# A change to a kernel

A Trainium2 kernel in Tile for eight cores. Each change is traced through the code before it is run; then its result is given, and at the end why.

## The inputs

From the reference program:

~~~python
kernel_name = 'mk_conv_preact_d1_conv_nchw768_a461b6'
_drawn_inputs = setup_float32
def setup_float32(seed: int = 0):
    np.random.seed(seed)
    _w = jnp.asarray
    def _rec_inputs():
        import jax
        import jax.numpy as jnp
        _gk = jax.random.key(0)
        x = -0.0001538 + 1 * jax.random.normal(jax.random.fold_in(_gk, 1), (8, 768, 32, 32), jnp.float32)
        return x
    x = _rec_inputs()
    def _L0_conv_setup():
        import jax, jax.numpy as jnp
        import numpy as np
        HEADS = 12
        key = jax.random.key(0)
        ks = jax.random.split(key, 5)
        B, C, H, W = (8, 768, 32, 32)
        s = 1.0 / np.sqrt(C)
        x = jax.random.normal(ks[0], (B, C, H, W), dtype=jnp.float32)
        Wq = jax.random.normal(ks[1], (C, C), dtype=jnp.float32) * s
        Wk = jax.random.normal(ks[2], (C, C), dtype=jnp.float32) * s
        Wv = jax.random.normal(ks[3], (C, C), dtype=jnp.float32) * s
        Wp = jax.random.normal(ks[4], (C, C), dtype=jnp.float32) * s
        return {'x': x, 'Wq': Wq, 'Wk': Wk, 'Wv': Wv, 'Wp': Wp}
    _L0_conv_all = _L0_conv_setup()
    _L0_conv_in = {k: v for k, v in _L0_conv_all.items() if k in ('Wq', 'Wk', 'Wv', 'Wp', )}
    del _L0_conv_all
    return {
        "x": x,
        "L0_conv_Wq": _L0_conv_in["Wq"],
        "L0_conv_Wk": _L0_conv_in["Wk"],
        "L0_conv_Wv": _L0_conv_in["Wv"],
        "L0_conv_Wp": _L0_conv_in["Wp"],
    }
def setup_float32(seed=0):
    import zlib
    import numpy as np
    out = dict(_drawn_inputs(seed))
    spreads = {}
    factors = {}
    for name, (base, spread) in spreads.items():
        noise = np.random.default_rng([zlib.crc32(name.encode()), seed]).standard_normal(out[name].shape)
        drawn = base * np.exp(spread * noise) if base else spread * noise
        out[name] = jnp.asarray(drawn.astype(out[name].dtype))
    for name, factor in factors.items():
        out[name] = (out[name] * factor).astype(out[name].dtype)
    return out
def setup_inputs():
    return {k: jnp.asarray(v).astype(jnp.bfloat16) for k, v in setup_float32(0).items()}
~~~

## The kernel

This version passes the check below.

~~~python
import ml_dtypes
import numpy as np
import concourse.bass as bass
import concourse.tile as tile
from concourse import mybir
from concourse.kernels.custom_comms.operand import get_peer_info
from concourse.libnrt import PhysicalAddress
from concourse.replica_groups import logical_to_physical_core_id
BF = mybir.dt.bfloat16
F32 = mybir.dt.float32
AF = mybir.ActivationFunctionType
ALU = mybir.AluOpType
ENG = mybir.EngineType
CHUNKS = [(0, 768), (768, 256)]
JP = 1
def input_shard_spec():
    return {"x": (("core_a", "core_b", "hbm"), None, None, None)}
def kernel(tc, ins, outs):
    nc = tc.nc
    xd = ins["x"].rearrange("o (p j) h w -> p (o j) (h w)", j=6)
    outd = outs[0].rearrange("b (p j) h w -> p b j (h w)", j=6)
    wd = {k: ins["L0_conv_W" + k] for k in "qkvp"}
    ident_d = nc.inline_tensor(np.eye(128).astype(ml_dtypes.bfloat16), name="ident_c")
    grp = np.kron(np.eye(32), np.full((4, 4), 1.0 / 24)).astype(np.float32)
    grp_d = nc.inline_tensor(grp, name="grp_c")
    from contextlib import ExitStack
    es = ExitStack()
    pers = es.enter_context(tc.sbuf_pool(name="pers", bufs=1))
    psS = es.enter_context(tc.psum_pool(name="psS", bufs=2))
    psV = es.enter_context(tc.psum_pool(name="psV", bufs=1))
    psM = es.enter_context(tc.psum_pool(name="psM", bufs=2))
    ptp = es.enter_context(tc.sbuf_pool(name="ptp", bufs=6))
    atp = es.enter_context(tc.sbuf_pool(name="atp", bufs=3))
    early = ExitStack()
    ep = early.enter_context(tc.sbuf_pool(name="early", bufs=1))
    x = pers.tile([128, 6, 1024], BF, name="x")
    ident = pers.tile([128, 128], BF, name="ident")
    G = pers.tile([128, 128], F32, name="G")
    kT = pers.tile([128, 6, 1024], BF, name="kT")
    qT = pers.tile([128, 6, 1024], BF, name="qT")
    V = pers.tile([128, 8, 12, 65], BF, name="V")
    aT = pers.tile([128, 6, 1024], BF, name="aT")
    WpT = pers.tile([128, 6, 768], BF, name="WpT")
    xn = ep.tile([128, 6, 1024], BF, name="xn")
    WT = {k: ep.tile([128, 6, 768], BF, name="WT" + k) for k in "qkv"}
    Wn = {k: ep.tile([128, 24, 192], BF, name="Wn" + k) for k in "kqvp"}
    def load_w(k, c0, c1, eng):
        for P in range(4):
            if k == "p":
                src = wd[k].rearrange("(C k) (ci P i) -> P k C ci i", k=32, P=4, i=32)[P]
                for ci in range(6):
                    eng.dma_start(out=Wn[k][32 * P : 32 * P + 32, c0:c1, 32 * ci : 32 * ci + 32], in_=src[:, c0:c1, ci, :])
            else:
                src = wd[k].rearrange("(C k) (P e) -> P k C e", k=32, P=4)[P]
                eng.dma_start(out=Wn[k][32 * P : 32 * P + 32, c0:c1, :], in_=src[:, c0:c1, :])
    Wf = {k: ep.tile([128, 768], BF, name="Wf" + k) for k in "kq"}
    nc.sync.dma_start(out=ident[:], in_=ident_d[:, :])
    for j in range(6):
        nc.sync.dma_start(out=x[:, j, :], in_=xd[:, j, :])
    for k in "kq":
        nc.sync.dma_start(out=Wf[k][:], in_=wd[k][0:128, :])
    nc.sync.dma_start(out=G[:], in_=grp_d[:, :])
    load_w("v", 0, 12, nc.sync)
    load_w("k", 4, 24, nc.sync)
    load_w("q", 4, 24, nc.sync)
    load_w("v", 12, 24, nc.sync)
    load_w("p", 0, 24, nc.sync)
    nc.gpsimd.memset(V[:, :, :, 64:65], 1.0)
    epst = pers.tile([128, 1], F32, name="epst")
    nc.gpsimd.memset(epst[:], 1e-5)
    warm = pers.tile([128, 1], F32, name="warm")
    nc.scalar.activation(warm[:], epst[:], AF.Sqrt)
    def wt_unit(k, t):
        def go():
            if k == "p":
                src = Wn[k][:, 4 * t : 4 * t + 4, :].rearrange("p C (j i) -> p j C i", j=6)
                dst = WpT
            else:
                src = Wn[k][:, 4 * t : 4 * t + 4, :].rearrange("p C (i j) -> p j C i", j=6)
                dst = WT[k]
            for j in range(6):
                nc.vector.transpose(dst[:, j, 128 * t : 128 * t + 128], src[:, j])
        return go
    DT, AT = (0, 2, 4, 5), (1, 3)
    st = pers.tile([128, 8, 6], F32, name="st")
    sa = pers.tile([128, 4], F32, name="sa")
    junk = ep.tile([128, 1024], BF, name="junk")
    for i, j in enumerate(DT):
        for h in range(2):
            nc.vector.bn_stats(st[:, 2 * i + h, :], x[:, j, 512 * h : 512 * h + 512])
    for i, j in enumerate(AT):
        nc.scalar.activation(junk[:], x[:, j, :], AF.Copy, accum_out=sa[:, i : i + 1])
        nc.scalar.activation(junk[:], x[:, j, :], AF.Square, accum_out=sa[:, 2 + i : 3 + i])
    for k in "kq":
        pm = psM.tile([128, 6, 128], BF, name="mt")
        for j in range(6):
            nc.tensor.transpose(pm[:, j, :], Wf[k][:, j:768:6], ident[:])
        nc.scalar.activation(WT[k][:, :, 0:128], pm[:], AF.Copy)
    sb = pers.tile([128, 2], F32, name="sb")
    nc.vector.tensor_reduce(sb[:], sa[:].rearrange("p (s i) -> p s i", i=2), axis=mybir.AxisListType.X, op=ALU.add)
    nc.vector.tensor_scalar(sb[:], sb[:], 1.0 / 1024, None, op0=ALU.mult)
    mv = pers.tile([128, 2], F32, name="mv")
    nc.vector.bn_aggr(mv[:], st[:])
    m2 = pers.tile([128, 2], F32, name="m2")
    nc.vector.scalar_tensor_tensor(mv[:, 1:2], mv[:, 0:1], mv[:, 0:1], mv[:, 1:2], op0=ALU.mult, op1=ALU.add)
    nc.vector.scalar_tensor_tensor(m2[:], mv[:], 4.0, sb[:], op0=ALU.mult, op1=ALU.add)
    gps = psV.tile([128, 2], F32, name="pv0")
    nc.tensor.matmul(gps[:], G[:], m2[:], start=True, stop=True)
    gs = pers.tile([128, 2], F32, name="gs")
    nc.vector.tensor_copy(gs[:], gps[:])
    nvar = pers.tile([128, 1], F32, name="nvar")
    nc.vector.scalar_tensor_tensor(nvar[:], gs[:, 0:1], gs[:, 0:1], gs[:, 1:2], op0=ALU.mult, op1=ALU.subtract)
    sd = pers.tile([128, 1], F32, name="sd")
    nc.scalar.activation(sd[:], nvar[:], AF.Sqrt, bias=epst[:], scale=-1.0)
    rstd = pers.tile([128, 1], F32, name="rstd")
    nc.vector.reciprocal(rstd[:], sd[:])
    nmr = pers.tile([128, 1], F32, name="nmr")
    nc.vector.scalar_tensor_tensor(nmr[:], gs[:, 0:1], -1.0, rstd[:], op0=ALU.mult, op1=ALU.mult)
    for j in range(6):
        if j in (2, 5):
            nc.scalar.activation(xn[:, j, :], x[:, j, :], AF.Identity, bias=nmr[:], scale=rstd[:])
        else:
            nc.vector.tensor_scalar(xn[:, j, :], x[:, j, :], gs[:, 0:1], rstd[:], op0=ALU.subtract, op1=ALU.mult)
    nc.scalar.activation(warm[:], epst[:], AF.Exp)
    def qk_unit(k, dst, pair, n0, w):
        def go():
            pm = psM.tile([128, w], F32, name="mt")
            for j in range(6):
                nc.tensor.matmul(pm[:], WT[k][:, j, pair * 128 : pair * 128 + 128], xn[:, j, n0 : n0 + w], start=j == 0, stop=j == 5)
            nc.vector.tensor_copy(dst[:, pair, n0 : n0 + w], pm[:])
        return go
    def v_unit(half, mt):
        def go():
            pm = psM.tile([128, 6, 64], F32, name="mt")
            for j in range(6):
                nc.tensor.matmul(pm[:], xn[:, j, mt * 128 : mt * 128 + 128], WT["v"][:, j, half * 384 : half * 384 + 384], start=j == 0, stop=j == 5)
            nc.vector.tensor_copy(V[:, mt, half * 6 : half * 6 + 6, 0:64], pm[:])
        return go
    macros = []
    for c, (n0, w) in enumerate(CHUNKS):
        nbs = w // 128
        for pair in range(6):
            blocks = [(mt, nb) for mt in range(8) for nb in range(nbs)]
            slots = [blocks[i : i + 4] for i in range(0, len(blocks), 4)]
            for i in range(0, len(slots), 2):
                macros.append((c, pair, slots[i : i + 2], i == 0, i + 2 >= len(slots)))
    first = {}
    last = {}
    fmt = {}
    for i, (c, pair, sl, _, _) in enumerate(macros):
        for q in sl:
            for mt, nb in q:
                fmt.setdefault((c, pair, mt), i)
    for i, (c, pair, _, _, _) in enumerate(macros):
        first.setdefault((c, pair), i)
        last[(c, pair)] = i
    fillers = []
    def add(dl, ea, cost, fn):
        fillers.append((dl, len(fillers), ea, cost, fn))
    for t in range(3):
        add(0.05, 0, 0, wt_unit("v", t))
    for t in range(3, 6):
        add(first[(0, 3)] - 3, 0, 0, wt_unit("v", t))
    for t in range(1, 6):
        add(first[(0, t)] - 2, 0, 0, wt_unit("k", t))
        add(first[(0, t)] - 2, 0, 0, wt_unit("q", t))
    for mt in range(8):
        add(fmt[(0, 0, mt)] + 1, 0, 1180, v_unit(0, mt))
    for mt in range(8):
        add(fmt[(0, 3, mt)] + 1, 0, 1180, v_unit(1, mt))
    for pair in range(6):
        f = first[(0, pair)]
        if pair:
            add(f, 0, 1580, qk_unit("k", kT, pair, 0, 512))
            add(f, 0, 1580, qk_unit("q", qT, pair, 0, 512))
            add(f, 0, 1580, qk_unit("q", qT, pair, 512, 512))
        add(fmt[(0, pair, 4)], 0, 1580, qk_unit("k", kT, pair, 512, 512))
    fillers = fillers
    late = []
    attn = {}
    def tr_unit(c, pair):
        n0, w = CHUNKS[c]
        nbs = w // 128
        def go():
            pm = psM.tile([128, w], BF, name="mt")
            for nb in range(nbs):
                nc.tensor.transpose(pm[:, nb * 128 : nb * 128 + 128], attn[(c, pair)][:, nb, :], ident[:])
            nc.vector.tensor_copy(aT[:, pair, n0 : n0 + w], pm[:])
        return go
    for c, (n0, w) in enumerate(CHUNKS):
        for pair in range(6):
            e = last[(c, pair)] + 2
            add(e + 0.5, e, 66 * w / 128, tr_unit(c, pair))
    for t in range(6):
        add(first[(1, 0)] - 14 + 2 * t, 12, 0, wt_unit("p", t))
    state = {}
    def S_mms(k):
        c, pair, slots, _, _ = macros[k]
        n0, w = CHUNKS[c]
        for si, sl in enumerate(slots):
            sp = psS.tile([128, 2, 512], F32, name="S")
            runs = []
            for i, (mt, nb) in enumerate(sl):
                if runs and runs[-1][0] == mt:
                    runs[-1][3] += 1
                else:
                    runs.append([mt, nb, i, 1])
            for mt, nb, i, cnt in runs:
                for h in range(2):
                    r = slice(64 * h, 64 * h + 64)
                    nc.tensor.matmul(
                        sp[:, h, i * 128 : (i + cnt) * 128],
                        kT[r, pair, mt * 128 : mt * 128 + 128],
                        qT[r, pair, n0 + nb * 128 : n0 + (nb + cnt) * 128],
                        start=True, stop=True,
                    )
            pt = ptp.tile([128, 2, 512], BF, name="PT")
            nc.scalar.activation(pt[:], sp[:], AF.Exp, scale=0.125)
            state[(k, si)] = pt
    pvt = {}
    def PV_mms(k):
        c, pair, slots, isf, isl = macros[k]
        n0, w = CHUNKS[c]
        nbs = w // 128
        if isf:
            pvt[0] = psV.tile([128, nbs, 65], F32, name="pv0")
            pvt[1] = psV.tile([128, nbs, 65], F32, name="pv1")
        for si, sl in enumerate(slots):
            pt = state.pop((k, si))
            for i, (mt, nb) in enumerate(sl):
                for h in range(2):
                    nc.tensor.matmul(
                        pvt[h][:, nb, :],
                        pt[:, h, i * 128 : i * 128 + 128],
                        V[:, mt, 2 * pair + h, :],
                        start=(mt == 0 and nb == 0), stop=(mt == 7 and nb == nbs - 1),
                        skip_group_check=True,
                    )
        if isl:
            at = atp.tile([128, nbs, 128], BF, name="attn")
            for h in range(2):
                rc = atp.tile([128, nbs, 1], F32, name="rc%d" % h)
                nc.vector.reciprocal(rc[:], pvt[h][:, :, 64:65])
                nc.vector.tensor_tensor(at[:, :, 64 * h : 64 * h + 64], pvt[h][:, :, 0:64], rc[:].to_broadcast([128, nbs, 64]), op=ALU.mult)
            attn[(c, pair)] = at
    def run_fillers(k, force=False):
        pass
    opened = {}
    def proj_unit(c, j, n0, w, ot, jj, off):
        def go():
            pm = psM.tile([128, w], F32, name="mt")
            for ci in range(6):
                nc.tensor.matmul(pm[:], WpT[:, ci, j : 768 : 6], aT[:, ci, n0 : n0 + w], start=ci == 0, stop=ci == 5)
            nc.vector.tensor_tensor(ot[:, jj, off : off + w], pm[:], x[:, j, n0 : n0 + w], op=ALU.add)
        return go
    ms = tc.manual_schedule(engines={ENG.PE, ENG.Activation})
    ms.__enter__()
    pk = psM.tile([128, 512], F32, name="mt")
    pq = psM.tile([128, 512], F32, name="mt")
    for j in (0, 1, 2, 3, 4, 5):
        nc.tensor.matmul(pk[:], WT["k"][:, j, 0:128], xn[:, j, 0:512], start=j == 0, stop=j == 5)
        nc.tensor.matmul(pq[:], WT["q"][:, j, 0:128], xn[:, j, 0:512], start=j == 0, stop=j == 5)
    nc.vector.tensor_copy(kT[:, 0, 0:512], pk[:])
    nc.scalar.activation(qT[:, 0, 0:512], pq[:], AF.Copy)
    qk_unit("q", qT, 0, 512, 512)()
    NM = len(macros)
    order = sorted(fillers)
    total = sum(f[3] for f in order)
    nph1 = first[(1, 0)]
    done_cost = 0.0
    def pump(k, lim, budget):
        used = 0.0
        while order:
            f = None
            for g in order:
                if g[2] <= k:
                    f = g
                    break
            if f is None:
                break
            if f[0] > lim and used >= budget:
                break
            order.remove(f)
            f[4]()
            used += f[3]
        return used
    ph1_cost = sum(f[3] for f in order if f[0] < nph1 + 1)
    for k in range(nph1):
        if k > 0:
            pass
        S_mms(k)
        if k > 0:
            PV_mms(k - 1)
        rem = sum(f[3] for f in order if f[0] < nph1)
        pump(k, k + 1, rem / (nph1 - k))
    pump(nph1, nph1, 0)
    early.close()
    lp = es.enter_context(tc.sbuf_pool(name="late", bufs=1))
    otp = es.enter_context(tc.sbuf_pool(name="otp", bufs=1))
    pieces = []
    for c, (n0, w) in enumerate(CHUNKS):
        for j0 in range(0, 6, JP):
            rv = lp.tile([128, 7, JP * w], BF, name="rv_%d_%d" % (c, j0))
            ot = otp.tile([128, JP, w], BF, name="ot_%d_%d" % (c, j0))
            pieces.append((c, j0, rv, ot))
    def add_proj(c):
        n0, w = CHUNKS[c]
        e = last[(c, 5)] + 2
        for c2, j0, rv, ot in pieces:
            if c2 != c:
                continue
            for jj in range(JP):
                for o in range(0, w, 512):
                    ww = min(512, w - o)
                    order.append((NM + 1, 10000 + len(order), e, 6 * ww * 0.513, proj_unit(c, j0 + jj, n0 + o, ww, ot, jj, o)))
    add_proj(0)
    order.sort()
    for k in range(nph1, NM):
        S_mms(k)
        PV_mms(k - 1)
        rem = sum(f[3] for f in order if f[2] < NM)
        pump(k, k + 1, rem / (NM - k))
    PV_mms(NM - 1)
    pump(NM + 10, NM + 10, 0)
    add_proj(1)
    pump(NM + 10, NM + 10, 0)
    ms.__exit__(None, None, None)
    with tc.collective(replica_groups=[list(range(8))], shared_outs=[p[2][:] for p in pieces], sems=len(pieces)) as cc:
        for arm in tc.SwitchCoreId([ENG.Pool, ENG.SP], n=128):
            r = arm.logical % 8
            base = arm.logical - r
            pas = [PhysicalAddress.from_phys(logical_to_physical_core_id(base + i, arm.node_id_4), node_id=arm.node_id_4) for i in range(8)]
            if r == 0:
                cc.wait_entry_barrier(synchronizes=[p[2][:] for p in pieces])
                infos = [get_peer_info(pas[i], pas[0]) for i in range(1, 8)]
                tot = sum(bin(i.peer_dma_mask).count("1") for i in infos)
                for i, (c, j0, rv, ot) in enumerate(pieces):
                    n0, w = CHUNKS[c]
                    for jj in range(JP):
                        nc.sync.dma_start(out=outd[:, 0, j0 + jj, n0 : n0 + w], in_=ot[:, jj, :])
                    cc.wait_inc(cc.sems[i], tot, acquire=[rv[:]])
                    for jj in range(JP):
                        nc.sync.dma_start(out=outd[:, 1:8, j0 + jj, n0 : n0 + w], in_=rv[:, :, jj * w : (jj + 1) * w])
            else:
                pi = get_peer_info(pas[r], pas[0])
                for i, (c, j0, rv, ot) in enumerate(pieces):
                    cc.remote_dma(rv[:, r - 1, :], ot[:].rearrange("p j n -> p (j n)"), remote_sem=cc.sems[i], pid=pi.peer_pid, routing_id=pi.peer_routing_id, dma_engine_mask=pi.peer_dma_mask)
    es.close()
~~~

## The check

Each version is built for the chip and then run in the instruction-level simulator with its race detector on. The run must end, and the outputs must be finite and agree with the reference within bounds. A version can fail by a data race, a semaphore race, a deadlock, NaN or inf, wrong values, a read of memory that it has not written, or a refusal by the build. The simulator fills memory that was never written with NaN and refuses most reads of bytes that still belong to an earlier tile. Tile gives a tile its slot at its first write; tiles of one tag take their slots in the order in which the code first writes them, while other ready work may be reordered; a deadlock over slots is found when the kernel is built. The race detector takes semaphore waits and drains, with what follows from them, as order. Queue order serves between TensorE's matmuls and transposes, except in the row-tile case below; on another engine it does not order a compute instruction's write after an earlier compute instruction's read, whatever the distance. It also counts as data races, when nothing orders them, two engines on one PSUM bank and 32-partition quadrant, reads included; two matmuls from different row tiles of one tiling mode into one bank and quadrant; and two Pool instructions in which different Q7 cores both read or both write the same 16 partitions, the cores being counted from each operand's start partition. A wait on an engine's compute instruction covers its earlier compute instructions. Most reads of SBUF or PSUM bytes last written under another tensor's name are refused, padding included.

## Change 1, to the kernel above

~~~diff
--- before.py
+++ after.py
@@ -1,18 +1,21 @@
+from contextlib import ExitStack
 import ml_dtypes
 import numpy as np
 import concourse.bass as bass
 import concourse.tile as tile
-from concourse import mybir
+from concourse import bass_isa, mybir
 from concourse.kernels.custom_comms.operand import get_peer_info
 from concourse.libnrt import PhysicalAddress
 from concourse.replica_groups import logical_to_physical_core_id
 BF = mybir.dt.bfloat16
 F32 = mybir.dt.float32
+I32 = mybir.dt.int32
 AF = mybir.ActivationFunctionType
 ALU = mybir.AluOpType
+AX = mybir.AxisListType
 ENG = mybir.EngineType
-CHUNKS = [(0, 768), (768, 256)]
-JP = 1
+CHUNKS = [(0, 512), (512, 256), (768, 256)]
+SAFE = 1120.0
 def input_shard_spec():
     return {"x": (("core_a", "core_b", "hbm"), None, None, None)}
 def kernel(tc, ins, outs):
@@ -23,14 +26,14 @@
     ident_d = nc.inline_tensor(np.eye(128).astype(ml_dtypes.bfloat16), name="ident_c")
     grp = np.kron(np.eye(32), np.full((4, 4), 1.0 / 24)).astype(np.float32)
     grp_d = nc.inline_tensor(grp, name="grp_c")
-    from contextlib import ExitStack
     es = ExitStack()
     pers = es.enter_context(tc.sbuf_pool(name="pers", bufs=1))
     psS = es.enter_context(tc.psum_pool(name="psS", bufs=2))
     psV = es.enter_context(tc.psum_pool(name="psV", bufs=1))
     psM = es.enter_context(tc.psum_pool(name="psM", bufs=2))
     ptp = es.enter_context(tc.sbuf_pool(name="ptp", bufs=6))
-    atp = es.enter_context(tc.sbuf_pool(name="atp", bufs=3))
+    atp = es.enter_context(tc.sbuf_pool(name="atp", bufs=8))
+    smp = es.enter_context(tc.sbuf_pool(name="smp", bufs=2))
     early = ExitStack()
     ep = early.enter_context(tc.sbuf_pool(name="early", bufs=1))
     x = pers.tile([128, 6, 1024], BF, name="x")
@@ -41,35 +44,49 @@
     V = pers.tile([128, 8, 12, 65], BF, name="V")
     aT = pers.tile([128, 6, 1024], BF, name="aT")
     WpT = pers.tile([128, 6, 768], BF, name="WpT")
-    xn = ep.tile([128, 6, 1024], BF, name="xn")
-    WT = {k: ep.tile([128, 6, 768], BF, name="WT" + k) for k in "qkv"}
+    xn = pers.tile([128, 6, 1024], BF, name="xn")
+    WT = {"q": pers.tile([128, 6, 768], BF, name="WTq")}
+    for k in "kv":
+        WT[k] = ep.tile([128, 6, 768], BF, name="WT" + k)
     Wn = {k: ep.tile([128, 24, 192], BF, name="Wn" + k) for k in "kqvp"}
-    def load_w(k, c0, c1, eng):
+    ok = pers.tile([128, 3, 6], F32, name="ok")
+    okc = pers.tile([128, 3], F32, name="okc")
+    flag = {c: pers.tile([128, 1], I32, name="flag%d" % c) for c in (0, 1)}
+    kn = pers.tile([128, 6], F32, name="kn")
+    def load_w(k, c0, c1):
         for P in range(4):
             if k == "p":
                 src = wd[k].rearrange("(C k) (ci P i) -> P k C ci i", k=32, P=4, i=32)[P]
                 for ci in range(6):
-                    eng.dma_start(out=Wn[k][32 * P : 32 * P + 32, c0:c1, 32 * ci : 32 * ci + 32], in_=src[:, c0:c1, ci, :])
+                    nc.sync.dma_start(out=Wn[k][32 * P : 32 * P + 32, c0:c1, 32 * ci : 32 * ci + 32], in_=src[:, c0:c1, ci, :])
             else:
                 src = wd[k].rearrange("(C k) (P e) -> P k C e", k=32, P=4)[P]
-                eng.dma_start(out=Wn[k][32 * P : 32 * P + 32, c0:c1, :], in_=src[:, c0:c1, :])
-    Wf = {k: ep.tile([128, 768], BF, name="Wf" + k) for k in "kq"}
+                nc.sync.dma_start(out=Wn[k][32 * P : 32 * P + 32, c0:c1, :], in_=src[:, c0:c1, :])
+    PEW = [("k", 0), ("q", 0), ("v", 0), ("v", 1), ("v", 2)]
+    Wf = {u: ep.tile([128, 768], BF, name="Wf%s%d" % u) for u in PEW}
     nc.sync.dma_start(out=ident[:], in_=ident_d[:, :])
     for j in range(6):
         nc.sync.dma_start(out=x[:, j, :], in_=xd[:, j, :])
-    for k in "kq":
-        nc.sync.dma_start(out=Wf[k][:], in_=wd[k][0:128, :])
+    for k, t in PEW[:2]:
+        nc.sync.dma_start(out=Wf[(k, t)][:], in_=wd[k][128 * t : 128 * t + 128, :])
     nc.sync.dma_start(out=G[:], in_=grp_d[:, :])
-    load_w("v", 0, 12, nc.sync)
-    load_w("k", 4, 24, nc.sync)
-    load_w("q", 4, 24, nc.sync)
-    load_w("v", 12, 24, nc.sync)
-    load_w("p", 0, 24, nc.sync)
-    nc.gpsimd.memset(V[:, :, :, 64:65], 1.0)
+    for k, t in PEW[2:]:
+        nc.sync.dma_start(out=Wf[(k, t)][:], in_=wd[k][128 * t : 128 * t + 128, :])
+    load_w("k", 4, 24)
+    load_w("q", 4, 24)
+    load_w("v", 12, 24)
+    load_w("p", 0, 24)
     epst = pers.tile([128, 1], F32, name="epst")
     nc.gpsimd.memset(epst[:], 1e-5)
     warm = pers.tile([128, 1], F32, name="warm")
     nc.scalar.activation(warm[:], epst[:], AF.Sqrt)
+    sel = {"k": pers.tile([128, 2], BF, name="selk"), "q": pers.tile([128, 2], BF, name="selq")}
+    for k, val in (("k", 1.0), ("q", 64.0)):
+        nc.gpsimd.memset(sel[k][:], 0.0)
+        for h in range(2):
+            nc.gpsimd.memset(sel[k][64 * h : 64 * h + 64, h : h + 1], val)
+    nc.gpsimd.memset(V[:, :, :, 64:65], 1.0)
+    nc.gpsimd.memset(aT[:], 0.0)
     def wt_unit(k, t):
         def go():
             if k == "p":
@@ -81,6 +98,8 @@
             for j in range(6):
                 nc.vector.transpose(dst[:, j, 128 * t : 128 * t + 128], src[:, j])
         return go
+    ms = tc.manual_schedule(engines={ENG.PE, ENG.Activation})
+    ms.__enter__()
     DT, AT = (0, 2, 4, 5), (1, 3)
     st = pers.tile([128, 8, 6], F32, name="st")
     sa = pers.tile([128, 4], F32, name="sa")
@@ -91,13 +110,24 @@
     for i, j in enumerate(AT):
         nc.scalar.activation(junk[:], x[:, j, :], AF.Copy, accum_out=sa[:, i : i + 1])
         nc.scalar.activation(junk[:], x[:, j, :], AF.Square, accum_out=sa[:, 2 + i : 3 + i])
-    for k in "kq":
-        pm = psM.tile([128, 6, 128], BF, name="mt")
+    wu = psV.tile([128, 512], F32, name="pv1")
+    def warm_pe(n):
+        for _ in range(n):
+            nc.tensor.matmul(wu[:], ident[:], x[:, 0, 0:512], start=True, stop=True)
+    def pe_wt(u, pool, name):
+        k, t = u
+        pm = pool.tile([128, 6, 128], BF, name=name)
         for j in range(6):
-            nc.tensor.transpose(pm[:, j, :], Wf[k][:, j:768:6], ident[:])
-        nc.scalar.activation(WT[k][:, :, 0:128], pm[:], AF.Copy)
+            nc.tensor.transpose(pm[:, j, :], Wf[u][:, j:768:6], ident[:])
+        return WT[k][:, :, 128 * t : 128 * t + 128], pm[:]
+    warm_pe(10)
+    for u in PEW[:2]:
+        d, s = pe_wt(u, psM, "mt")
+        nc.scalar.activation(d, s, AF.Copy)
+    vw = [pe_wt(PEW[2], psS, "S"), pe_wt(PEW[3], psS, "S")]
+    nc.scalar.activation(*vw[0], AF.Copy)
     sb = pers.tile([128, 2], F32, name="sb")
-    nc.vector.tensor_reduce(sb[:], sa[:].rearrange("p (s i) -> p s i", i=2), axis=mybir.AxisListType.X, op=ALU.add)
+    nc.vector.tensor_reduce(sb[:], sa[:].rearrange("p (s i) -> p s i", i=2), axis=AX.X, op=ALU.add)
     nc.vector.tensor_scalar(sb[:], sb[:], 1.0 / 1024, None, op0=ALU.mult)
     mv = pers.tile([128, 2], F32, name="mv")
     nc.vector.bn_aggr(mv[:], st[:])
@@ -106,6 +136,7 @@
     nc.vector.scalar_tensor_tensor(m2[:], mv[:], 4.0, sb[:], op0=ALU.mult, op1=ALU.add)
     gps = psV.tile([128, 2], F32, name="pv0")
     nc.tensor.matmul(gps[:], G[:], m2[:], start=True, stop=True)
+    warm_pe(4)
     gs = pers.tile([128, 2], F32, name="gs")
     nc.vector.tensor_copy(gs[:], gps[:])
     nvar = pers.tile([128, 1], F32, name="nvar")
@@ -116,18 +147,27 @@
     nc.vector.reciprocal(rstd[:], sd[:])
     nmr = pers.tile([128, 1], F32, name="nmr")
     nc.vector.scalar_tensor_tensor(nmr[:], gs[:, 0:1], -1.0, rstd[:], op0=ALU.mult, op1=ALU.mult)
-    for j in range(6):
-        if j in (2, 5):
-            nc.scalar.activation(xn[:, j, :], x[:, j, :], AF.Identity, bias=nmr[:], scale=rstd[:])
-        else:
-            nc.vector.tensor_scalar(xn[:, j, :], x[:, j, :], gs[:, 0:1], rstd[:], op0=ALU.subtract, op1=ALU.mult)
+    XO = (0, 1, 2, 3, 4, 5)
+    for h in range(2):
+        cs = slice(512 * h, 512 * h + 512)
+        for j in XO:
+            if j in (2, 5):
+                nc.scalar.activation(xn[:, j, cs], x[:, j, cs], AF.Identity, bias=nmr[:], scale=rstd[:])
+            else:
+                nc.vector.tensor_scalar(xn[:, j, cs], x[:, j, cs], gs[:, 0:1], rstd[:], op0=ALU.subtract, op1=ALU.mult)
+    nc.scalar.activation(*vw[1], AF.Copy)
     nc.scalar.activation(warm[:], epst[:], AF.Exp)
-    def qk_unit(k, dst, pair, n0, w):
+    def evac_k(pair, n0, w, pm):
+        nc.vector.tensor_copy(kT[:, pair, n0 : n0 + w], pm)
+    def evac_q(pair, n0, w, pm):
+        nc.scalar.activation(qT[:, pair, n0 : n0 + w], pm, AF.Copy, scale=0.125)
+    def qk_unit(k, pair, n0, w):
         def go():
             pm = psM.tile([128, w], F32, name="mt")
             for j in range(6):
                 nc.tensor.matmul(pm[:], WT[k][:, j, pair * 128 : pair * 128 + 128], xn[:, j, n0 : n0 + w], start=j == 0, stop=j == 5)
-            nc.vector.tensor_copy(dst[:, pair, n0 : n0 + w], pm[:])
+            (evac_k if k == "k" else evac_q)(pair, n0, w, pm[:])
+            sq_unit(k, pair, n0, w)
         return go
     def v_unit(half, mt):
         def go():
@@ -136,6 +176,78 @@
                 nc.tensor.matmul(pm[:], xn[:, j, mt * 128 : mt * 128 + 128], WT["v"][:, j, half * 384 : half * 384 + 384], start=j == 0, stop=j == 5)
             nc.vector.tensor_copy(V[:, mt, half * 6 : half * 6 + 6, 0:64], pm[:])
         return go
+    sqs = {}
+    def sq_unit(k, pair, n0, w):
+        t = smp.tile([128, w], BF, name="sq%s%d" % (k, n0 if k == "k" else 0))
+        src = (kT if k == "k" else qT)[:, pair, n0 : n0 + w]
+        nc.vector.tensor_tensor(t[:], src, src, op=ALU.mult)
+        sqs[(k, pair, n0)] = t
+    def norm_unit(pair):
+        def go():
+            pm = psM.tile([128, 24], F32, name="mt")
+            for i, (k, n0) in enumerate((("k", 0), ("k", 512), ("q", 0))):
+                for b in range(4):
+                    o = 8 * i + 2 * b
+                    nc.tensor.matmul(pm[:, o : o + 2], sqs[(k, pair, n0)][:, 128 * b : 128 * b + 128], sel[k][:], start=True, stop=True)
+            m = smp.tile([128, 2], F32, name="nm")
+            nc.vector.tensor_reduce(m[:, 0:1], pm[:, 0:16], axis=AX.X, op=ALU.max)
+            nc.vector.tensor_reduce(m[:, 1:2], pm[:, 16:24], axis=AX.X, op=ALU.max)
+            a = smp.tile([128, 2], F32, name="na")
+            nc.gpsimd.partition_all_reduce(a[:], m[:], 128, bass_isa.ReduceOp.max)
+            nc.vector.tensor_scalar(ok[:, 0, pair : pair + 1], a[:, 0:1], a[:, 1:2], SAFE, op0=ALU.add, op1=ALU.is_le)
+            nc.vector.tensor_copy(kn[:, pair : pair + 1], a[:, 0:1])
+        return go
+    def norm_hi_unit(pair):
+        def go():
+            pm = psM.tile([128, 2, 4], F32, name="mt")
+            for b in range(4):
+                nc.tensor.matmul(pm[:, b // 2, 2 * (b % 2) : 2 * (b % 2) + 2], sqs[("q", pair, 512)][:, 128 * b : 128 * b + 128], sel["q"][:], start=True, stop=True)
+            m = smp.tile([128, 2], F32, name="nm")
+            nc.vector.tensor_reduce(m[:], pm[:], axis=AX.X, op=ALU.max)
+            a = smp.tile([128, 2], F32, name="na")
+            nc.gpsimd.partition_all_reduce(a[:], m[:], 128, bass_isa.ReduceOp.max)
+            nc.vector.tensor_scalar(ok[:, 1:3, pair], a[:], kn[:, pair : pair + 1], SAFE, op0=ALU.add, op1=ALU.is_le)
+        return go
+    def exact(n0, w):
+        for pair in range(6):
+            for nb in range(w // 128):
+                ns = slice(n0 + nb * 128, n0 + nb * 128 + 128)
+                at = atp.tile([128, 128], BF, name="xat")
+                for h in range(2):
+                    r = slice(64 * h, 64 * h + 64)
+                    sp = psS.tile([128, 2, 512], F32, name="S")
+                    for i in range(2):
+                        nc.tensor.matmul(sp[:, i, :], qT[r, pair, ns], kT[r, pair, 512 * i : 512 * i + 512], start=True, stop=True)
+                    mx = smp.tile([128, 1], F32, name="mx")
+                    nc.vector.tensor_reduce(mx[:], sp[:], axis=AX.XY, op=ALU.max)
+                    nc.vector.tensor_scalar(mx[:], mx[:], -1.0, None, op0=ALU.mult)
+                    z = smp.tile([128, 1], F32, name="z")
+                    p = ptp.tile([128, 2, 512], BF, name="PT")
+                    nc.scalar.activation(p[:], sp[:], AF.Exp, bias=mx[:], accum_out=z[:])
+                    tp = psM.tile([128, 8, 128], BF, name="mt")
+                    for mt in range(8):
+                        nc.tensor.transpose(tp[:, mt, :], p[:, mt // 4, 128 * (mt % 4) : 128 * (mt % 4) + 128], ident[:])
+                    pt = ptp.tile([128, 8, 128], BF, name="PT")
+                    nc.vector.tensor_copy(pt[:], tp[:])
+                    o = psM.tile([128, 64], F32, name="mt")
+                    for mt in range(8):
+                        nc.tensor.matmul(o[:], pt[:, mt, :], V[:, mt, 2 * pair + h, 0:64], start=mt == 0, stop=mt == 7)
+                    nc.vector.reciprocal(z[:], z[:])
+                    nc.vector.tensor_scalar(at[:, r], o[:], z[:], None, op0=ALU.mult)
+                tq = psM.tile([128, 128], BF, name="mt")
+                nc.tensor.transpose(tq[:], at[:], ident[:])
+                nc.vector.tensor_copy(aT[:, pair, ns], tq[:])
+    def guard(g, cs):
+        with_c = [CHUNKS[c] for c in cs]
+        nc.vector.tensor_reduce(okc[:, cs[0] : cs[-1] + 1], ok[:, cs[0] : cs[-1] + 1, :], axis=AX.X, op=ALU.min)
+        if len(cs) > 1:
+            nc.vector.tensor_reduce(okc[:, cs[0] : cs[0] + 1], okc[:, cs[0] : cs[-1] + 1], axis=AX.X, op=ALU.min)
+            for c in cs[1:]:
+                nc.vector.tensor_copy(okc[:, c : c + 1], okc[:, cs[0] : cs[0] + 1])
+        nc.vector.tensor_copy(flag[g][:], okc[:, cs[0] : cs[0] + 1])
+        v = nc.values_load(flag[g][0:1, 0:1], engines=(ENG.PE, ENG.Activation, ENG.DVE), min_val=0, max_val=1)
+        with tc.If(v == 0, preferred_fallthrough_block=False):
+            exact(with_c[0][0], sum(w for _, w in with_c))
     macros = []
     for c, (n0, w) in enumerate(CHUNKS):
         nbs = w // 128
@@ -144,40 +256,45 @@
             slots = [blocks[i : i + 4] for i in range(0, len(blocks), 4)]
             for i in range(0, len(slots), 2):
                 macros.append((c, pair, slots[i : i + 2], i == 0, i + 2 >= len(slots)))
-    first = {}
-    last = {}
-    fmt = {}
+    NM = len(macros)
+    first, last, fmt = {}, {}, {}
     for i, (c, pair, sl, _, _) in enumerate(macros):
+        first.setdefault((c, pair), i)
+        last[(c, pair)] = i
         for q in sl:
             for mt, nb in q:
                 fmt.setdefault((c, pair, mt), i)
-    for i, (c, pair, _, _, _) in enumerate(macros):
-        first.setdefault((c, pair), i)
-        last[(c, pair)] = i
-    fillers = []
+    nph1 = first[(1, 0)]
+    order = []
     def add(dl, ea, cost, fn):
-        fillers.append((dl, len(fillers), ea, cost, fn))
-    for t in range(3):
-        add(0.05, 0, 0, wt_unit("v", t))
-    for t in range(3, 6):
-        add(first[(0, 3)] - 3, 0, 0, wt_unit("v", t))
+        order.append((dl, len(order) + 1000 * len(state), ea, cost, fn))
+    state, pvt, attn = {}, {}, {}
+    seq = []
     for t in range(1, 6):
-        add(first[(0, t)] - 2, 0, 0, wt_unit("k", t))
-        add(first[(0, t)] - 2, 0, 0, wt_unit("q", t))
-    for mt in range(8):
+        seq += [("k", t), ("q", t)]
+        if t == 2:
+            seq += [("v", 3), ("v", 4), ("v", 5)]
+    seq += [("p", t) for t in range(6)]
+    for i, (k, t) in enumerate(seq):
+        add(0.9 * i + (1 if i else 0), max(0, int(0.9 * i)), 0, wt_unit(k, t))
+    for mt in range(2, 8):
         add(fmt[(0, 0, mt)] + 1, 0, 1180, v_unit(0, mt))
     for mt in range(8):
-        add(fmt[(0, 3, mt)] + 1, 0, 1180, v_unit(1, mt))
+        add(fmt[(0, 3, mt)] + 0.9, 0, 1180, v_unit(1, mt))
     for pair in range(6):
         f = first[(0, pair)]
         if pair:
-            add(f, 0, 1580, qk_unit("k", kT, pair, 0, 512))
-            add(f, 0, 1580, qk_unit("q", qT, pair, 0, 512))
-            add(f, 0, 1580, qk_unit("q", qT, pair, 512, 512))
-        add(fmt[(0, pair, 4)], 0, 1580, qk_unit("k", kT, pair, 512, 512))
-    fillers = fillers
-    late = []
-    attn = {}
+            add(f - 2, 0, 1580, qk_unit("k", pair, 0, 512))
+            add(f - 2, 0, 1580, qk_unit("k", pair, 512, 512))
+            add(f - 2, 0, 1580, qk_unit("q", pair, 0, 512))
+            add(f - 1, f - 2, 350, norm_unit(pair))
+        f = first[(1, pair)]
+        add(f - 2, 0, 1580, qk_unit("q", pair, 512, 512))
+        add(f - 1, f - 2, 120, norm_hi_unit(pair))
+    G0 = first[(0, 5)] + 1
+    add(G0, G0, 0, lambda: guard(0, [0]))
+    G1 = first[(1, 5)] + 1
+    add(G1, G1, 0, lambda: guard(1, [1, 2]))
     def tr_unit(c, pair):
         n0, w = CHUNKS[c]
         nbs = w // 128
@@ -185,15 +302,13 @@
             pm = psM.tile([128, w], BF, name="mt")
             for nb in range(nbs):
                 nc.tensor.transpose(pm[:, nb * 128 : nb * 128 + 128], attn[(c, pair)][:, nb, :], ident[:])
-            nc.vector.tensor_copy(aT[:, pair, n0 : n0 + w], pm[:])
+            d = aT[:, pair, n0 : n0 + w]
+            nc.vector.scalar_tensor_tensor(d, pm[:], okc[:, c : c + 1], d, op0=ALU.mult, op1=ALU.add)
         return go
     for c, (n0, w) in enumerate(CHUNKS):
         for pair in range(6):
-            e = last[(c, pair)] + 2
+            e = max(last[(c, pair)] + 2, G0 + 1 if c == 0 else G1 + 1)
             add(e + 0.5, e, 66 * w / 128, tr_unit(c, pair))
-    for t in range(6):
-        add(first[(1, 0)] - 14 + 2 * t, 12, 0, wt_unit("p", t))
-    state = {}
     def S_mms(k):
         c, pair, slots, _, _ = macros[k]
         n0, w = CHUNKS[c]
@@ -215,9 +330,8 @@
                         start=True, stop=True,
                     )
             pt = ptp.tile([128, 2, 512], BF, name="PT")
-            nc.scalar.activation(pt[:], sp[:], AF.Exp, scale=0.125)
+            nc.scalar.activation(pt[:], sp[:], AF.Exp, scale=ok[:, c, pair : pair + 1])
             state[(k, si)] = pt
-    pvt = {}
     def PV_mms(k):
         c, pair, slots, isf, isl = macros[k]
         n0, w = CHUNKS[c]
@@ -239,110 +353,88 @@
         if isl:
             at = atp.tile([128, nbs, 128], BF, name="attn")
             for h in range(2):
-                rc = atp.tile([128, nbs, 1], F32, name="rc%d" % h)
+                rc = smp.tile([128, nbs, 1], F32, name="rc%d" % h)
                 nc.vector.reciprocal(rc[:], pvt[h][:, :, 64:65])
                 nc.vector.tensor_tensor(at[:, :, 64 * h : 64 * h + 64], pvt[h][:, :, 0:64], rc[:].to_broadcast([128, nbs, 64]), op=ALU.mult)
             attn[(c, pair)] = at
-    def run_fillers(k, force=False):
-        pass
-    opened = {}
-    def proj_unit(c, j, n0, w, ot, jj, off):
+    def proj_unit(c, j, n0, w):
         def go():
             pm = psM.tile([128, w], F32, name="mt")
             for ci in range(6):
                 nc.tensor.matmul(pm[:], WpT[:, ci, j : 768 : 6], aT[:, ci, n0 : n0 + w], start=ci == 0, stop=ci == 5)
-            nc.vector.tensor_tensor(ot[:, jj, off : off + w], pm[:], x[:, j, n0 : n0 + w], op=ALU.add)
-        return go
-    ms = tc.manual_schedule(engines={ENG.PE, ENG.Activation})
-    ms.__enter__()
+            nc.vector.tensor_tensor(x[:, j, n0 : n0 + w], pm[:], x[:, j, n0 : n0 + w], op=ALU.add)
+        return go
     pk = psM.tile([128, 512], F32, name="mt")
     pq = psM.tile([128, 512], F32, name="mt")
-    for j in (0, 1, 2, 3, 4, 5):
+    for j in XO:
         nc.tensor.matmul(pk[:], WT["k"][:, j, 0:128], xn[:, j, 0:512], start=j == 0, stop=j == 5)
         nc.tensor.matmul(pq[:], WT["q"][:, j, 0:128], xn[:, j, 0:512], start=j == 0, stop=j == 5)
-    nc.vector.tensor_copy(kT[:, 0, 0:512], pk[:])
-    nc.scalar.activation(qT[:, 0, 0:512], pq[:], AF.Copy)
-    qk_unit("q", qT, 0, 512, 512)()
-    NM = len(macros)
-    order = sorted(fillers)
-    total = sum(f[3] for f in order)
-    nph1 = first[(1, 0)]
-    done_cost = 0.0
+    evac_k(0, 0, 512, pk[:])
+    evac_q(0, 0, 512, pq[:])
+    sq_unit("k", 0, 0, 512)
+    sq_unit("q", 0, 0, 512)
+    d, s = pe_wt(PEW[4], psS, "S")
+    nc.vector.tensor_copy(d, s)
+    qk_unit("k", 0, 512, 512)()
+    wt_unit(*seq[0])()
+    order.remove(min(order))
+    v_unit(0, 0)()
+    v_unit(0, 1)()
+    norm_unit(0)()
     def pump(k, lim, budget):
         used = 0.0
-        while order:
-            f = None
-            for g in order:
-                if g[2] <= k:
-                    f = g
-                    break
-            if f is None:
-                break
-            if f[0] > lim and used >= budget:
+        while True:
+            order.sort()
+            f = next((g for g in order if g[2] <= k), None)
+            if f is None or (f[0] > lim and used >= budget):
                 break
             order.remove(f)
             f[4]()
             used += f[3]
-        return used
-    ph1_cost = sum(f[3] for f in order if f[0] < nph1 + 1)
-    for k in range(nph1):
-        if k > 0:
-            pass
+    rvs = {}
+    for k in range(NM):
+        if k == nph1:
+            early.close()
+            lp = es.enter_context(tc.sbuf_pool(name="late", bufs=1))
+            for c, (n0, w) in enumerate(CHUNKS):
+                for j in range(6):
+                    rvs[(c, j)] = lp.tile([128, 7, w], BF, name="rv_%d_%d" % (c, j))
+        for c in (0, 1):
+            if k == last[(c, 5)] + 2:
+                for j in range(6):
+                    add(NM + 1, k, 6 * CHUNKS[c][1] * 0.513, proj_unit(c, j, *CHUNKS[c]))
         S_mms(k)
-        if k > 0:
+        if k:
             PV_mms(k - 1)
-        rem = sum(f[3] for f in order if f[0] < nph1)
-        pump(k, k + 1, rem / (nph1 - k))
-    pump(nph1, nph1, 0)
-    early.close()
-    lp = es.enter_context(tc.sbuf_pool(name="late", bufs=1))
-    otp = es.enter_context(tc.sbuf_pool(name="otp", bufs=1))
-    pieces = []
-    for c, (n0, w) in enumerate(CHUNKS):
-        for j0 in range(0, 6, JP):
-            rv = lp.tile([128, 7, JP * w], BF, name="rv_%d_%d" % (c, j0))
-            ot = otp.tile([128, JP, w], BF, name="ot_%d_%d" % (c, j0))
-            pieces.append((c, j0, rv, ot))
-    def add_proj(c):
-        n0, w = CHUNKS[c]
-        e = last[(c, 5)] + 2
-        for c2, j0, rv, ot in pieces:
-            if c2 != c:
-                continue
-            for jj in range(JP):
-                for o in range(0, w, 512):
-                    ww = min(512, w - o)
-                    order.append((NM + 1, 10000 + len(order), e, 6 * ww * 0.513, proj_unit(c, j0 + jj, n0 + o, ww, ot, jj, o)))
-    add_proj(0)
-    order.sort()
-    for k in range(nph1, NM):
-        S_mms(k)
-        PV_mms(k - 1)
-        rem = sum(f[3] for f in order if f[2] < NM)
-        pump(k, k + 1, rem / (NM - k))
+        if k < nph1:
+            rem = sum(f[3] for f in order if f[0] < nph1)
+            pump(k, k + 1, rem / (nph1 - k))
+        else:
+            rem = sum(f[3] for f in order if f[2] < NM)
+            pump(k, k + 1, rem / (NM - k))
     PV_mms(NM - 1)
     pump(NM + 10, NM + 10, 0)
-    add_proj(1)
-    pump(NM + 10, NM + 10, 0)
+    for j in range(6):
+        proj_unit(2, j, *CHUNKS[2])()
     ms.__exit__(None, None, None)
-    with tc.collective(replica_groups=[list(range(8))], shared_outs=[p[2][:] for p in pieces], sems=len(pieces)) as cc:
+    pieces = [(c, j) for c in range(len(CHUNKS)) for j in range(6)]
+    with tc.collective(replica_groups=[list(range(8))], shared_outs=[rvs[p][:] for p in pieces], sems=len(pieces)) as cc:
         for arm in tc.SwitchCoreId([ENG.Pool, ENG.SP], n=128):
             r = arm.logical % 8
             base = arm.logical - r
             pas = [PhysicalAddress.from_phys(logical_to_physical_core_id(base + i, arm.node_id_4), node_id=arm.node_id_4) for i in range(8)]
             if r == 0:
-                cc.wait_entry_barrier(synchronizes=[p[2][:] for p in pieces])
+                cc.wait_entry_barrier(synchronizes=[rvs[p][:] for p in pieces])
                 infos = [get_peer_info(pas[i], pas[0]) for i in range(1, 8)]
                 tot = sum(bin(i.peer_dma_mask).count("1") for i in infos)
-                for i, (c, j0, rv, ot) in enumerate(pieces):
+                for i, (c, j) in enumerate(pieces):
                     n0, w = CHUNKS[c]
-                    for jj in range(JP):
-                        nc.sync.dma_start(out=outd[:, 0, j0 + jj, n0 : n0 + w], in_=ot[:, jj, :])
-                    cc.wait_inc(cc.sems[i], tot, acquire=[rv[:]])
-                    for jj in range(JP):
-                        nc.sync.dma_start(out=outd[:, 1:8, j0 + jj, n0 : n0 + w], in_=rv[:, :, jj * w : (jj + 1) * w])
+                    nc.sync.dma_start(out=outd[:, 0, j, n0 : n0 + w], in_=x[:, j, n0 : n0 + w])
+                    cc.wait_inc(cc.sems[i], tot, acquire=[rvs[(c, j)][:]])
+                    nc.sync.dma_start(out=outd[:, 1:8, j, n0 : n0 + w], in_=rvs[(c, j)][:])
             else:
                 pi = get_peer_info(pas[r], pas[0])
-                for i, (c, j0, rv, ot) in enumerate(pieces):
-                    cc.remote_dma(rv[:, r - 1, :], ot[:].rearrange("p j n -> p (j n)"), remote_sem=cc.sems[i], pid=pi.peer_pid, routing_id=pi.peer_routing_id, dma_engine_mask=pi.peer_dma_mask)
+                for i, (c, j) in enumerate(pieces):
+                    n0, w = CHUNKS[c]
+                    cc.remote_dma(rvs[(c, j)][:, r - 1, :], x[:, j, n0 : n0 + w], remote_sem=cc.sems[i], pid=pi.peer_pid, routing_id=pi.peer_routing_id, dma_engine_mask=pi.peer_dma_mask)
     es.close()
~~~

### Trace

1. Hunks in order.
- Header: imports, `CHUNKS` of 512, 256, 256, `SAFE`.
- Pools: `atp` 8 deep, new `smp` 2 deep. `xn` and `WTq` move to `pers`; new tiles `ok`, `okc`, `flag`, `kn`.
- Loads: five `Wf` tiles. New Pool memsets of `sel` and `aT`.
- The manual schedule now opens before the statistics. `warm_pe` writes tag `pv1`; `pe_wt` uses tags `mt` and `S`.
- `xn` is written in halves; q is scaled by 0.125 at evacuation; `sq_unit` is added.
- `norm_unit`, `norm_hi_unit`, `exact` and `guard` (a runtime If) are added.
- The fillers are reordered; `tr_unit` multiplies by `okc` and adds into `aT`; Exp takes its scale from `ok`.
- The projection writes into `x`; the collective sends from `x`.

2. Macro numbers. Chunk 0 has nbs=4: 32 blocks, 8 slots, 4 macros per pair, so macros 0..23. Chunks 1 and 2 have 2 macros per pair: 24..35 and 36..47. Thus `nph1`=24, `NM`=48, `G0`=21, `G1`=35.

3. SBUF in bytes per partition, since the late pool is large.
- Big `pers` tiles: x 12288, ident 256, G 512, kT+qT 24576, V 12480, aT 12288, WpT 9216, xn 12288, WTq 9216, which is 93120. The small ones padded to 32 add 832: 93952.
- `ptp` 12288; `atp` 8*(1024+256)=10240; `smp` 2*(3*1024+6*32)=6528. Running total 123008.
- Late: 7*1024*2*6=86016, total 209024. The Trainium skill's SBUF page gives about 208 KiB usable, 212992. About 3.9 KiB is left.
- Early: 18432+36864+7680+2048=65024, total 188032. It fits.

4. PSUM: `S` takes 2*2 banks, `pv0` and `pv1` one each, `mt` two: eight. `tp` of [128,8,128] bf16 is exactly 2048 bytes. `pe_wt` in `S` needs 1536. All fit.

5. Start-up slots. `S` is taken by v0 and v1, then v2 needs v0's slot; `nc.scalar.activation(*vw[0], AF.Copy)`, earlier in the code, frees it. `mt`: k and q are evacuated by ACT before `pk`, `pq`. `wu` has no reader and is dropped before `pvt[1]`, whose first matmul has start set. No cycle here.

6. Are all `sel` bytes written before use? The tile is zeroed, then column h on partitions 64h..64h+63 gets 1 or 64. For h=1 the second memset starts at partition 64, so its core 0 writes what core 4 of the full memset wrote. Queue order on Pool would not serve. These are overlapping writes of one tile, a WAW dependency that Tile tracks and for which it generates semaphores. Whether one is elided on the same engine cannot be read from the lines, so a small risk of a race remains.

7. Does the guard's flag hold 1? q is scaled by 1/8, squared and weighted by 64, giving |q|². Normalised x and weights of scale 1/sqrt(768) give about 64 per head, with maxima well below 200. |q|²+|k|² is far below 1120, so `ok` is 1.0. Under that bound q·k/8 ≤ 70, and exp(70)=2.5e30 is finite. Exp with scale 1 on pre-scaled q equals the old formula.

8. Is `ok` written before each Exp? `norm_unit(pair)` has deadline f-1, forced by the pump at k=f-2; for pair 1 (f=4), qk at k=1 and norm at k=2. `norm_hi_unit` writes `ok[:, 1:3, pair]` by k=f-2 with f=24+2*pair, before `S_mms(f)`; `kn` was written in phase 1. Closed.

9. Weights before use. Wt q1 (deadline 1.9) runs before its qk at 2. K2 (2.8) and q2 (3.7) run at k=2 and 3, the pair 2 qk at k=4 and 5. V3..v5 are done by k=6; `v_unit(1,0)` first runs near k=9. K3 runs at k=6 just ahead of its qk. `k5`, `q5` are done by k=10, and p by k=17, before `early.close()` at 24.

10. `smp` tags are two deep: can `sqq0` cycle? Counted cost below deadline 24: 16520+23700+1750+1580+120+1320=44990, about 1875 per trip, so in phase 1 at most one pair is ahead of its norm. After k=17 there remain norm5 350, hi0 1580, norm_hi0 120 and five transposes 1320.
- k=18: norm5, then q-high of pair 0 (350<561).
- k=19: budget 288, nothing eligible with an earlier deadline, q-high of pair 1.
- k=20: budget 360, q-high of pair 2.
- k=21: the guard, then q-high of pair 3.
- k=22: transposes and `norm_hi_unit(0)`, whose earliest trip is 22.
Pair 2's square therefore needs pair 0's slot, which is released only after `norm_hi_unit(0)` on PE at k=22.

11. Does that block? Pair 2's PE matmuls are evacuated by ACT's `evac_q`, which does not read the square. PE and ACT are in manual order and nothing of theirs before k=22 waits for the square. The stalled `tensor_tensor` is on DVE, which is not in the manual set, so later ready DVE work may pass it. The If lies between: pair 2's square precedes it in code, its release follows. An If is scheduled as a discrete unit; if earlier DVE work had to be placed before it, this would be a slot deadlock. The If's contents do not depend on that square, so as a unit it may pass. Open, the main risk.

12. Slots inside the If at k=21: two `PT` tiles of macro 21 are live with PV after the guard; `exact` needs two of the other four. `mt` and `S` have no reader after the If among earlier tiles. `pv0`, `pv1` are not touched.

13. `attn`: chunk 0 holds up to five tiles until k=22, chunk 1 five until k=36; eight slots suffice.

14. `tr_unit` reads and writes `aT`, zeroed by Pool; `okc` column 0 comes from guard 0, columns 1 and 2 from guard 1, earlier in code. With okc=1 the result is attn. PSUM is one tensor input only, so the operands are legal.

15. Sort keys: equal deadlines are parted by their second fields, so functions are never compared.

16. Projection in place: xn and statistics are read long before; each piece of x is written once by DVE, and the store and remote DMA depend on it. `rvs` keeps the one barrier, with semaphore and slice per piece, 18 of each.

17. Forecast: values and space hold. The riskiest new access is the `sqq0` reuse across the guard at k=20..22, closed only by DVE being free to pass it and the If being a separate unit. Second is the Pool memset pair. A pass is moderately likelier than a slot deadlock.

Verdict before the run: it passes the check (chance of passing: 60 in 100).

### Result

The version deadlocked.

~~~text
concourse.bass_interp.DeadlockException: Deadlock detected!
Tile sqq0_1457 (needed by I-1458, InstTensorTensor from kernel.py::183) is waiting for a slot of tag 'sqq0' (without tag= or offset=, a tile's tag is its name) of pool 'smp' (bufs=2); all of that tag's slots are held by sqq0_1378, sqq0_1414.
Tile PT_1510 (needed by I-1501, BassTileConditionalBlock from kernel.py::249) is waiting for a slot of tag 'PT' (without tag= or offset=, a tile's tag is its name) of pool 'ptp' (bufs=6); only 2 of that tag's slots are held (by PT_1462, PT_1467), but this control-flow block can't start until as many are free as its body uses.
If the tiles on a line above must be live at the same time, raise bufs= for their tag or give some of them another tag.
Core 0, ins I-3087, InstMatmult from kernel.py::168 deadlocked waiting for instruction I-3084, InstMatmult from kernel.py::238 to start in instruction I-3087
Core 0, ins I-3087, InstMatmult from kernel.py::168 deadlocked waiting for instruction I-1501, BassTileConditionalBlock from kernel.py::249 to start in instruction I-3087
Core 0, ins I-3088, InstMatmult from kernel.py::168 deadlocked waiting for instruction I-3084, InstMatmult from kernel.py::238 to start in instruction I-3088
Core 0, ins I-3088, InstMatmult from kernel.py::168 deadlocked waiting for instruction I-3087, InstMatmult from kernel.py::168 to start in instruction I-3088
Core 0, ins I-3089, InstMatmult from kernel.py::168 deadlocked waiting for instruction I-3088, InstMatmult from kernel.py::168 to start in instruction I-3089
Core 0, ins I-3091, InstMatmult from kernel.py::168 deadlocked waiting for instruction I-3084, InstMatmult from /op
~~~

## Trying a fix

The message blocks the If I-1501 on tag 'PT': two of six slots are held, and four free ones are not enough for its body. PT_1462 and PT_1467 are likely macro 21's tiles. `guard(0, [0])` runs in the pump of k=21, while `PV_mms(21)`, their last reader, is emitted at k=22, behind the If in PE's manual order, so neither can start. Step 12 counted two free slots as enough. `guard(1, [1, 2])` repeats this at k=35. The sqq0 line is step 10's chain: sqq0_1457 waits for squares whose `norm_hi_unit` follows the guard. The set-off is `guard` inside the pump, with q-high units eligible from trip 0. A repair can drain PT before each guard and keep the high squares behind the first. Ordering does both; separate exact tiles would need 4096 bytes where about 3,800 remain.

~~~diff
--- before.py
+++ after.py
@@ -290,5 +290,5 @@
             add(f - 1, f - 2, 350, norm_unit(pair))
         f = first[(1, pair)]
-        add(f - 2, 0, 1580, qk_unit("q", pair, 512, 512))
+        add(f - 2, f - 2, 1580, qk_unit("q", pair, 512, 512))
         add(f - 1, f - 2, 120, norm_hi_unit(pair))
     G0 = first[(0, 5)] + 1
@@ -405,6 +405,8 @@
                     add(NM + 1, k, 6 * CHUNKS[c][1] * 0.513, proj_unit(c, j, *CHUNKS[c]))
         S_mms(k)
-        if k:
+        if k and k - 1 not in (G0, G1):
             PV_mms(k - 1)
+        if k in (G0, G1):
+            PV_mms(k)
         if k < nph1:
             rem = sum(f[3] for f in order if f[0] < nph1)
~~~

At k=21 and k=35 `PV_mms(k)` runs before the pump and is skipped one trip later, so no PT tile is live when the If starts and all six slots are free. Each high square is made and read in one trip, from k=22 on, ahead of its S at 24 or later. No bytes are added; attn stays within six of eight slots. The remaining risk is a fault in the If, the Pool memsets or the collective that the deadlock hid. Chance of passing: 72 in 100.

The patched version passed the check.

The run confirms that draining `PT` before both guards and holding the upper q units back clears the deadlock; the patched version was not run on a chip. Neither hunk was tested alone. The patch cures the fault, but gives up the one-trip lag of `PV_mms` behind `S_mms` at both guards and the upper q work before k=22. Separate tags for the two `PT` tiles of `exact`, with one slot each, would fit in SBUF if `atp` lost one slot, which frees 1280 bytes.

## Why change 1 failed

The message states the deciding rule: a control-flow block cannot start until as many slots of a tag are free as its body uses. Ordinary tiles take their slots one by one at first write. `exact` asks for two `PT` tiles per head and block of 128 queries, 6*4*2*2 = 96 for chunk 0, over six slots. Four free did not suffice, so its need is likely all six.

Before the change there was no If, and a `PT` tile waited only for readers ahead of it in PE's manual order.

Whether the `sqq0` line alone would stop the build was not run.

On a chip. The build stops while the instructions are being ordered, so no program exists and nothing reaches a chip.

The trace in hindsight. Step 12 went wrong: "`exact` needs two of the other four". It counted peak liveness inside the body, as if the block could start with fewer slots free than its body uses. Setting `p = ptp.tile(...)` and `pt = ptp.tile(...)` in `exact` beside `PV_mms(k - 1)`, which leaves macro k's two tiles unread across every guard, would have shown the conflict.

Step 11 placed the danger at the If but assumed that the block "may pass". It could not start, whatever DVE did. Steps 10 and 11 did find the second wait: the recount gives upper q units at k=18, 19 and 20, and the message's three `sqq0` tiles agree. Step 11's claim that nothing in `exact` depends on that square holds.

The `sel` memset pair of step 6 is unchanged in the patched version, and the check accepted it. The ranking in step 17 left `PT` out.

To carry over. When a conditional block is added in Tile, list each tag its body shares with code outside. For each, check that as many slots as the block needs can be free at its start without any reader that has to come after the block, as the manual engine order made it here.
